# A change to a kernel

A Trainium2 kernel in raw Bass for eight cores. Each change is traced through the code before it is run; then its result is given, and at the end why.

## The inputs

From the reference program:

~~~python
kernel_name = 'mk_xattn_seq_d2_seqx_r8_d480f5'
~~~

The reference program's inputs, by name, type and shape, before any split over the cores:

~~~text
x: float32 [8, 256, 128]
ctx_1024: float32 [8, 256, 128]
fside_1x16xSxS2_0: float32 [1, 16, 256, 256]
mask_BxSxS2_bk1: bool [8, 256, 256]
mask_BxSxS2_bk0: bool [8, 256, 256]
L0_xattn_attn_2d_bias: float32 [1, 16, 256, 256]
L0_xattn_sa_wq: float32 [128, 128]
L0_xattn_sa_bq: float32 [128]
L0_xattn_sa_wk: float32 [128, 128]
L0_xattn_sa_bk: float32 [128]
L0_xattn_sa_wv: float32 [128, 128]
L0_xattn_sa_bv: float32 [128]
L0_xattn_sa_wo: float32 [128, 128]
L0_xattn_sa_bo: float32 [128]
L0_xattn_sa_g: float32 [128]
L0_xattn_sa_b: float32 [128]
L0_xattn_ca_wq: float32 [128, 128]
L0_xattn_ca_bq: float32 [128]
L0_xattn_ca_wk: float32 [128, 128]
L0_xattn_ca_bk: float32 [128]
L0_xattn_ca_wv: float32 [128, 128]
L0_xattn_ca_bv: float32 [128]
L0_xattn_ca_wo: float32 [128, 128]
L0_xattn_ca_bo: float32 [128]
L0_xattn_ca_g: float32 [128]
L0_xattn_ca_b: float32 [128]
L0_xattn_ff_w1: float32 [128, 512]
L0_xattn_ff_b1: float32 [512]
L0_xattn_ff_w2: float32 [512, 128]
L0_xattn_ff_b2: float32 [128]
L0_xattn_ff_g: float32 [128]
L0_xattn_ff_b: float32 [128]
L1_xattn_qn_w: float32 [128]
L1_xattn_qn_b: float32 [128]
L1_xattn_cn_w: float32 [128]
L1_xattn_cn_b: float32 [128]
L1_xattn_n2_w: float32 [128]
L1_xattn_n2_b: float32 [128]
L1_xattn_q_w: float32 [128, 128]
L1_xattn_kv_w: float32 [128, 256]
L1_xattn_proj_w: float32 [128, 128]
L1_xattn_proj_b: float32 [128]
L1_xattn_fc1_w: float32 [128, 512]
L1_xattn_fc1_b: float32 [512]
L1_xattn_fc2_w: float32 [512, 128]
L1_xattn_fc2_b: float32 [128]
~~~

## The kernel

This version passes the check below. Parts that the changes do not touch are left out, as marked.

~~~python
import concourse.bass as bass
from concourse import mybir
from contextlib import ExitStack
B, S, D, H, F = 8, 256, 128, 16, 512
P = 128
HD = D // H
KT = S // P
EPS = 1e-5
MASKED = -2.0 ** 100
SCALE = {"A": float(D) ** -0.5, "C": float(D) ** -0.5, "L": float(HD) ** -0.5}
CORES = 8
HALVES = S // P
NB = B * HALVES // CORES
JOBS = [("A", 0), ("C", 0), ("A", 1), ("C", 1), ("L", 0), ("L", 1)]
HG = 4
NG = H // HG
PAIR = 2
UNITS = H // PAIR
HALF_UNITS = UNITS // 2
N_UNITS = UNITS * len(JOBS)
QK = P + S
ALL, QUERIES, KEYS = slice(0, QK), slice(0, P), slice(P, QK)
PARTS = 4
Q_HI, Q_LO, K_HI, K_LO = slice(0, 2), slice(2, 4), slice(0, 4, 2), slice(1, 4, 2)
PACKS = {
# ... lines 26 to 32 left out
    "last": [("Lq", PARTS * D), ("Lo", D), ("fc1", F), ("fc2", F)],
}
UNDER = {"start1": ("last", 0), "start2": ("last", 2 * P)}
NC = F // P
COLUMN = {"Aq": 0, "Ak": 1, "Cq": 2, "Ck": 3, "b1": 4, "fc1_b": 8, "Av": 12, "Cv": 13, "gK": 14, "bK": 15,
          "gQ": 16, "bQ": 17, "gN": 18, "bN": 19, "lo_rows": 20, "q_lo": 21, "k_lo": 22,
          "first_q": 23, "first_k": 27}
VECTORS = ["Ao_b", "gA", "bA", "Co_b", "gC", "bC", "ff_b2", "gF", "bF", "Lo_b", "fc2_b"]
S_BANKS, T_BANKS, STAGE_BANKS = 3, 2, 2
LEAD_S, LEAD_M = 3, 3
N_SHIFTED = 5
N_PROBS = 2
WARM_UPS = 5
PLACES = {
    "tensor": {
        -3: [("first0", "A", 0), ("first1", "A", 0), ("first2", "A", 0)], -1: [("first3", "A", 0)],
        0.25: [("qk", "C", 0), ("v", "A", 0)], 1.25: [("v", "C", 0)], 1.5: [("qk", "A", 1)], 4.25: [("qk", "C", 1)],
        5.5: [("v", "C", 1)], 6.5: [("v", "A", 1)], 11: [("kT", "K", 0), ("fin", "A", 0)], 11.25: [("k", "L", 0)],
        12: [("oT", "A", 0)], 13.5: [("oproj", "A", 0)], 17.25: [("v", "L", 0)], 18.5: [("fin", "C", 0)],
        19.25: [("kT", "K", 1)], 20: [("oT", "C", 0), ("v", "L", 1), ("oproj", "C", 0)], 20.25: [("k", "L", 1)],
        22.25: [("ffT", "F", 0)], 23: [("ff1_1", "F", 0), ("ff1_0", "F", 0)], 24.25: [("ff2", "F", 0)],
        28.5: [("qT", "Q", 0)], 29: [("fin", "A", 1), ("q", "L", 0), ("oT", "A", 1), ("oproj", "A", 1)],
        33.25: [("fin", "C", 1)], 34.5: [("oT", "C", 1)], 35.25: [("oproj", "C", 1)], 37.25: [("ffT", "F", 1)],
        38.25: [("ff1_0", "F", 1), ("ff1_1", "F", 1)], 38.5: [("ff2", "F", 1)],
        40: [("fin", "L", 0), ("oT", "L", 0), ("qT", "Q", 1), ("q", "L", 1)], 42: [("oproj", "L", 0)],
        45.5: [("nT", "N", 0)], 47.5: [("fc1_1", "N", 0)],
        49: [("fc1_0", "N", 0), ("fin", "L", 1), ("oT", "L", 1), ("oproj", "L", 1), ("fc2", "N", 0), ("nT", "N", 1),
             ("fc1_0", "N", 1), ("fc1_1", "N", 1), ("fc2", "N", 1)],
    },
# ... lines 62 to 72 left out
    "vector": {
        -3: [("first0", "A", 0), ("first1", "A", 0), ("identity", "I", 0), ("parts0", "A", 0), ("parts1", "A", 0)],
        -2: [("first2", "A", 0), ("first3", "A", 0)], 0: [("parts2", "A", 0)],
        1: [("parts3", "A", 0), ("qk", "C", 0)], 4: [("qk", "A", 1), ("stats", "K", 0)], 6: [("qk", "C", 1)],
        8: [("norm", "K", 0)], 10: [("fin", "A", 0)], 12: [("k", "L", 0)], 13: [("oproj", "A", 0)],
        17: [("stats", "K", 1)], 18: [("norm", "K", 1)], 19: [("fin", "C", 0)],
        20: [("norm", "A", 0), ("oproj", "C", 0), ("norm", "C", 0)], 22: [("k", "L", 1), ("ff1_1", "F", 0)],
        25: [("ff2", "F", 0)], 26: [("norm", "F", 0), ("stats", "Q", 0), ("norm", "Q", 0)],
        29: [("fin", "A", 1), ("q", "L", 0), ("oproj", "A", 1)], 31: [("norm", "A", 1)], 34: [("fin", "C", 1)],
        36: [("oproj", "C", 1)], 38: [("norm", "C", 1), ("ff1_1", "F", 1), ("ff2", "F", 1), ("norm", "F", 1)],
        40: [("stats", "Q", 1), ("fin", "L", 0), ("norm", "Q", 1), ("q", "L", 1)], 43: [("oproj", "L", 0)],
        44: [("norm", "N", 0)], 48: [("fin", "L", 1)],
        49: [("oproj", "L", 1), ("norm", "N", 1), ("fc2", "N", 0), ("fc2", "N", 1)],
    },
    "gpsimd": {
        3: [("stats", "K", 0)], 11: [("resA", "A", 0)], 16: [("stats", "K", 1), ("resA", "A", 1)],
        18: [("oproj", "A", 0)], 19: [("norm", "A", 0), ("oproj", "C", 0)], 25: [("ff2", "F", 0)],
        26: [("stats", "Q", 0)], 28: [("oproj", "A", 1), ("norm", "F", 0)], 32: [("norm", "A", 1)],
        34: [("oproj", "C", 1)], 40: [("ff2", "F", 1), ("stats", "Q", 1)], 42: [("norm", "F", 1)],
        43: [("oproj", "L", 0)], 46: [("oproj", "L", 1)],
    },
}
KEEP_WARM = {("first2", "A", 0): 6, ("oproj", "C", 1): 1, ("q", "L", 1): 2, ("fc2", "N", 0): 3, ("oT", "L", 0): 5,
             ("v", "C", 1): 2, ("oproj", "L", 1): 4, ("k", "L", 0): 3, ("v", "A", 0): 3, ("oT", "L", 1): 4,
             ("fc1_0", "N", 0): 1}
TRANSFERS = [
    ("pack", "start"), ("pack", "start1"), ("row", "mask_A0"), ("pack", "start2"), ("pack", "values"), ("bias", "A", 0),
    ("bias", "A", 1), ("pack", "cross"), ("bias", "A", 2), ("bias", "A", 3), ("pack", "second"), ("row", "c0"),
    ("stack", "qk", "C", 0), ("bias", "C", 0), ("bias", "C", 1), ("bias", "C", 2), ("bias", "C", 3),
    ("stack", "qk", "A", 1), ("row", "vectors"), ("row", "x0"), ("row", "mask_A1"), ("row", "mask_L0"), ("pack", "late"),
    ("stack", "qk", "C", 1), ("row", "x1"), ("row", "c1"), ("stack", "k", "L", 0),
    ("stack", "k", "L", 1), ("row", "mask_L1"), ("pack", "last"),
]
SHIFTED_BY_SCALAR = [2, 3, 5, 11, 12, 16, 18, 19, 20, 23, 28, 31, 33, 35, 37, 39, 40, 43, 44, 46]
LEAD_A = 2
START = UNITS * JOBS.index(("L", 1))
AT_ONCE = (2 * JOBS.index(("C", 1)) + 1, 2 * JOBS.index(("L", 0)) + 1, 2 * JOBS.index(("L", 1)) + 1)
FIRST_STEP, LAST_STEP = -LEAD_S, N_UNITS + 1
IN_SCORE_BANKS = [("fc1_0", "N", 0), ("fc1_1", "N", 0)]
def agenda(engine, step):
    return PLACES[engine].get(step, [])
def number_stage_banks():
    places = PLACES["tensor"]
    uses = [use for step in sorted(places) for use in places[step] if use not in IN_SCORE_BANKS]
    return {use: (n % STAGE_BANKS, n // STAGE_BANKS) for n, use in enumerate(uses)} \
        | {use: (STAGE_BANKS + n, 0) for n, use in enumerate(IN_SCORE_BANKS)}
USES = number_stage_banks()
def unit_of(u):
    return u // UNITS, u % UNITS // HALF_UNITS, u % HALF_UNITS
def head(m, j, n):
    return (PAIR * m + n) * HG + j
def ahead(step, lead):
    units = range(step, step + lead + 1) if step == START else [step + lead]
    return [u for u in units if 0 <= u < N_UNITS and not step < START <= u]
def two_layers(nc: bass.Bass, t_packs, t_x, t_c, t_mask_a, t_mask_l, t_bias_a, t_bias_c, t_vectors, t_out):
    f32, f32r, bf16, u8 = mybir.dt.float32, mybir.dt.float32r, mybir.dt.bfloat16, mybir.dt.uint8
    ALU, ACT = mybir.AluOpType, mybir.ActivationFunctionType
    with ExitStack() as ctx:
        def sb(name, shape, dt=f32):
            return ctx.enter_context(nc.sbuf_tensor(name, shape, dt))
        def bank(name):
            return ctx.enter_context(nc.psum_tensor(name, [P, 512], f32))
        def sem(name):
            return ctx.enter_context(nc.semaphore(name))
        jobs = [f"{layer}{b}" for layer, b in JOBS]
        batches = range(NB)
        packs = {n: sb(f"pack_{n}", [P, sum(w for _, w in parts)]) for n, parts in PACKS.items() if n not in UNDER}
        packed = {}
        for n, parts in PACKS.items():
            at = 0
            if n in UNDER:
                over, first = UNDER[n]
                packs[n] = packs[over][:, first:first + sum(w for _, w in parts)]
            for part, width in parts:
                packed[part] = packs[n][:, at:at + width]
                at += width
        identity = packed["identity"]
        xT, cT = [packed[f"xT{b}"] for b in batches], [packed[f"cT{b}"] for b in batches]
        x_tok, c_tok = [sb(f"x_tok{b}", [P, D]) for b in batches], [sb(f"c_tok{b}", [P, KT, D]) for b in batches]
        mask8 = {f"{k}{b}": sb(f"mask8_{k}{b}", [P, S], u8) for k in "AL" for b in batches}
        mask = {f"{k}{b}": sb(f"mask_{k}{b}", [P, S], bf16) for k in "AL" for b in batches}
        bias = {"A": sb("bias_a", [P, UNITS, PAIR, S]), "C": sb("bias_c", [P, UNITS, PAIR, S])}
        vectors = sb("vectors", [P, len(VECTORS), D])
        identity16 = sb("identity16", [P, P], bf16)
        ones = sb("ones", [1, P])
        zeros = sb("zeros", [P, 512], bf16)
        warm_up, minus_half = sb("warm_up", [P, 1]), sb("minus_half", [P, KT])
        q_plain = {j: sb(f"q_plain_{j}", [P, P]) for j in jobs[1:] if j[0] in "AC"}
        qk_parts = {j: sb(f"qk_parts_{j}", [P, PARTS, QK], f32r) for j in jobs if j[0] in "AC"}
        for b in batches:
            qk_parts[f"L{b}"] = qk_parts[f"A{b}"]
        first_plain = packs["late"][:, 0:2 * QK].rearrange("p (n c) -> p n c", n=2)
        first_hi = packs["late"][:, 2 * QK:4 * QK].rearrange("p (n c) -> p n c", n=2).bitcast(f32r)
        q_hi = sb("q_hi", [P, NG, P], f32r)
        stacks = {j: sb(f"stacks_{j}", [P, NG, QK], f32r) for j in jobs if j[0] in "AC"}
        for b in batches:
            stacks[f"L{b}"] = stacks[f"A{b}"]
        values = {j: sb(f"values_{j}", [P, KT, H, HD + 1]) for j in jobs}
        neg_max = {j: sb(f"neg_max_{j}", [P, H]) for j in jobs}
        shifted = sb("shifted", [P, N_SHIFTED, PAIR, S])
        probsT = sb("probsT", [P, N_PROBS, HALF_UNITS, PAIR, KT, P])
        headsT = {j: sb(f"headsT_{j}", [P, NG, P]) for j in jobs}
        sums = {j: sb(f"sums_{j}", [P, H]) for j in jobs}
        inverse = {j: sb(f"inverse_{j}", [P, H]) for j in jobs}
        attended = {j: sb(f"attended_{j}", [P, H, HD]) for j in jobs}
        attendedT = {j: sb(f"attendedT_{j}", [P, P]) for j in jobs}
        residual = {j: sb(f"residual_{j}", [P, D]) for j in jobs}
        tiles = {"A": 1, "C": 1, "F": 1, "Q": 1, "K": KT, "N": 1}
        norms = [f"{k}{b}" for k in tiles for b in batches]
        summed = {n: sb(f"summed_{n}", [P, D]) for n in norms if n[0] in "ACFN"}
        stats = {n: sb(f"stats_{n}", [P, tiles[n[0]], 6]) for n in norms}
        mean_var = {n: sb(f"mean_var_{n}", [P, tiles[n[0]], 2]) for n in norms}
        rstd = {n: sb(f"rstd_{n}", [P, tiles[n[0]]]) for n in norms}
        centred = {n: sb(f"centred_{n}", [P, D]) for n in norms if n[0] in "ACF"}
# ... lines 187 to 189 left out
        base = [sb(f"base{b}", [P, D]) for b in batches]
        def vec(name):
            return vectors[:, VECTORS.index(name), :]
        def column(name, n=0):
            return packed["columns"][:, COLUMN[name] + n:COLUMN[name] + n + 1]
# ... lines 195 to 197 left out
        stage_bank = [bank(f"stage_bank{n}") for n in range(STAGE_BANKS)] + score_bank[:len(IN_SCORE_BANKS)]
        scores_ready = sem("scores_ready")
        maxima_ready = sem("maxima_ready")
        shifted_ready = sem("shifted_ready")
        shifted_ready_act = sem("shifted_ready_act")
        turned = sem("turned")
        exps_ready = sem("exps_ready")
        heads_ready = sem("heads_ready")
        heads_copied = sem("heads_copied")
        stage_filled = [sem(f"stage_filled{n}") for n in range(len(stage_bank))]
        stage_read = [sem(f"stage_read{n}") for n in range(len(stage_bank))]
        first_hi_ready = sem("first_hi_ready")
        first_stacks = sem("first_stacks")
        hi_ready = {j: sem(f"hi_ready_{j}") for j in jobs}
        stacks_in = {j: [sem(f"stacks_in_{j}{g}") for g in range(NG)] for j in jobs}
        vector_steps = sem("vector_steps")
        variance_ready = {n: sem(f"variance_ready_{n}") for n in norms}
        rstd_ready = {n: sem(f"rstd_ready_{n}") for n in norms}
        centred_ready = {n: sem(f"centred_ready_{n}") for n in norms if n[0] in "ACF"}
        normed_ready = {n: sem(f"normed_ready_{n}") for n in norms}
        residual_ready = {j: sem(f"residual_ready_{j}") for j in jobs}
        base_ready = [sem(f"base_ready{b}") for b in batches]
        mask_ready = {n: sem(f"mask_ready_{n}") for n in mask}
        const_steps = sem("const_steps")
        query_bias = sem("query_bias")
        pads_ready = sem("pads_ready")
        load = {n: sem(f"load_{n}") for n in [*PACKS, "vectors"]}
        load |= {f"{n}{b}": sem(f"load_{n}{b}") for n in ("x", "c", "mask_A", "mask_L") for b in batches}
        bias_in = {k: [sem(f"bias_in_{k}{n}") for n in range(NG)] for k in "AC"}
        stored = sem("stored")
        def stage_taken(eng, use):
            at, before = USES[use]
            eng.wait_ge(stage_read[at], before + 1)
        def stage_full(eng, use):
            at, before = USES[use]
            eng.wait_ge(stage_filled[at], before + 1)
            return stage_bank[at], stage_read[at]
        def stage_free(eng, use):
            at, before = USES[use]
            if before:
                eng.wait_ge(stage_read[at], before)
            return stage_bank[at], stage_filled[at]
        def source_of(layer, b):
            return {"A": (xT[b], xT[b]), "C": (xT[b], cT[b])}[layer] if layer != "L" \
                else (normedT[f"Q{b}"][:], normedT[f"K{b}"][:])
        def hidden_tiles(stage):
            first = int(stage[-1]) * NC // 2
            return range(first, first + NC // 2)
        def weighed_at(u):
            half, at = divmod(u - HALF_UNITS, HALF_UNITS)
            if half < 0 or half >= 2 * len(JOBS):
                return None
            if half in AT_ONCE:
                return (half, range(PAIR * KT)) if at == 0 else None
            return (half, (2 * at, 2 * at + 1)) if at < 2 else None
        def shifted_heads(u):
            by_scalar = sum(v <= u for v in SHIFTED_BY_SCALAR)
            return PAIR * (u + 1) - by_scalar, by_scalar
        def run(step):
            for u in range(FIRST_STEP, LAST_STEP + 1):
                step(u)
        block = ctx.enter_context(nc.Block())
        @block.sync
        def _(sp):
            def get(to, source, name):
                sp.dma_start(to, source).then_inc(load[name], 16)
            def pack(name):
                if name in ("late", "last"):
                    sp.wait_ge(first_stacks, NG)
                get(packs[name][:, :], t_packs[name], name)
            def load_rows(name):
                to, source = {
                    "x": (lambda b: (x_tok[b][:], t_x[b])),
                    "c": (lambda b: (c_tok[b][:], t_c[b].rearrange("(t p) d -> p t d", p=P))),
                    "mask_A": (lambda b: (mask8[f"A{b}"][:], t_mask_a[b])),
                    "mask_L": (lambda b: (mask8[f"L{b}"][:], t_mask_l[b])),
                    "vector": (lambda b: (vectors[:], t_vectors.rearrange("(a n) d -> a n d", a=1)
                                          .broadcast_to([P, len(VECTORS), D]))),
                }[name[:-1]](0 if name == "vectors" else int(name[-1]))
                get(to, source, name)
            def stack(*use):
                stage_taken(sp, use)
                cols = KEYS if use[0] == "k" else ALL
                job = f"{use[1]}{use[2]}"
                if use[1] == "L":
                    sp.wait_ge(scores_ready, UNITS * (JOBS.index(("A", use[2])) + 1))
                for g in range(NG):
                    rows = slice(g * HG * HD, (g + 1) * HG * HD)
                    sp.dma_start(stacks[job][:, g, cols].bitcast(f32), qk_parts[job][rows, :, cols].bitcast(f32))\
                        .then_inc(stacks_in[job][g], 16)
            def load_bias(k, n):
                source = {"A": t_bias_a, "C": t_bias_c}[k]
                units = slice(2 * n, 2 * n + 2)
                sp.dma_start(bias[k][:, units, :, :], source[:, units, :, :]).then_inc(bias_in[k][n], 16)
            moves = {"pack": pack, "bias": load_bias, "stack": stack, "row": load_rows}
            for what, *of in TRANSFERS:
                moves[what](*of)
            for b in batches:
                stage_taken(sp, ("fc2", "N", b))
                sp.dma_start(t_out[b], base[b][:]).then_inc(stored, 16)
            sp.wait_ge(stored, NB * 16)
        @block.tensor
        def _(pe):
            def scores(u):
                i, m, j = unit_of(u)
                (layer, b), job = JOBS[i], jobs[i]
                out = score_bank[u % S_BANKS]
                if j == 0:
                    if layer == "L" and m == 0:
                        stage_taken(pe, ("q", layer, b))
                    for n in range(PAIR):
                        if i == 0:
                            pe.wait_ge(first_stacks, PAIR * m + n + 1)
                            continue
                        pe.wait_ge(stacks_in[job][PAIR * m + n], 16)
                if u >= S_BANKS:
                    pe.wait_ge(maxima_ready, PAIR * (u - S_BANKS + 1))
                if layer == "A":
                    if m == j == 0:
                        pe.wait_ge(const_steps, 4)
                        pe.wait_ge(mask_ready[job], 1)
                    pe.matmul(out[:], identity16[:], mask[job][:].unsqueeze(1).broadcast_to([P, PAIR, S]),
                              start=True, stop=False, skip_group_check=True)
                rows = slice(32 * j, 32 * j + 32)
                for n in range(PAIR):
                    g = PAIR * m + n
                    last = pe.matmul(out[:, n * S:(n + 1) * S], stacks[job][rows, g, 0:P], stacks[job][rows, g, P:QK],
                                     start=layer != "A", stop=True, skip_group_check=True)
                last.then_inc(scores_ready, 1)
            def turn(u):
                out = turn_bank[u % T_BANKS]
                by_pool, by_scalar = shifted_heads(u)
                pe.wait_ge(shifted_ready, by_pool)
                if u in SHIFTED_BY_SCALAR:
                    pe.wait_ge(shifted_ready_act, by_scalar)
                if u >= T_BANKS:
                    pe.wait_ge(exps_ready, u - T_BANKS + 1)
                for n in range(PAIR):
                    for kt in range(KT):
                        at = (n * KT + kt) * P
                        last = pe.transpose(out[:, at:at + P], shifted[:, u % N_SHIFTED, n, kt * P:(kt + 1) * P],
                                            identity)
                last.then_inc(turned, 1)
            def weigh_values(half, parts):
                i, m = divmod(half, 2)
                job = jobs[i]
                if 0 in parts:
                    pe.wait_ge(exps_ready, HALF_UNITS * (half + 1))
                    if half >= 2:
                        pe.wait_ge(heads_copied, half - 1)
                    if m == 0:
                        if i == 0:
                            pe.wait_ge(pads_ready, len(jobs) + 2)
                        stage_taken(pe, ("v", *JOBS[i]))
                for part in parts:
# ... lines 353 to 376 left out
            def project_first(out, g):
                for cols, which in ((QUERIES, "q"), (KEYS, "k")):
                    last = pe.matmul(out[:, cols], packed[f"{which}{g}"], xT[0][:, 0:cols.stop - cols.start],
                                     start=True, stop=True)
                return last
            def transposes(out, sources):
                for n, source in enumerate(sources):
                    last = pe.transpose(out[:, n * P:(n + 1) * P], source, identity)
                return last
            def dense(use):
# ... lines 387 to 396 left out
                if stage.startswith("first"):
                    pe.wait_ge(load["start"], 16)
                    if stage != "first0":
                        pe.wait_ge(load["start1" if stage == "first1" else "start2"], 16)
                elif stage in ("qk", "v") and k in "AC":
                    pe.wait_ge(load["start" if b == 0 else "second"], 16)
                    if k == "C":
                        pe.wait_ge(load["cross"], 16)
# ... lines 405 to 409 left out
                elif stage == "fin":
                    pe.wait_ge(heads_copied, 2 * JOBS.index((k, b)) + 2)
                elif stage in ("kT", "qT", "nT", "ffT"):
                    norm = f"C{b}" if stage == "ffT" else name
                    pe.wait_ge(normed_ready[norm], 1)
                else:
# ... lines 416 to 418 left out
                    for use_before in before[stage]:
                        stage_taken(pe, use_before)
                    pe.wait_ge(load["last" if k in "LN" else "late"], 16)
                if stage in ("qk", "q", "k", "v"):
                    last = project(out, use)
# ... lines 424 to 466 left out
        def _(dve):
            steps = [0]
            def noted(instruction):
                instruction.then_inc(vector_steps, 1)
                steps[0] += 1
            def settled():
                dve.wait_ge(vector_steps, steps[0])
            def maximum(u):
                i, m, j = unit_of(u)
                (layer, b), job = JOBS[i], jobs[i]
                if layer in "AC" and b == 0 and j % 2 == 0:
                    dve.wait_ge(bias_in[layer][u % UNITS // 2], 16)
                if layer == "L" and m == j == 0:
                    dve.wait_ge(mask_ready[job], 1)
                if u >= N_SHIFTED:
                    dve.wait_ge(turned, u - N_SHIFTED + 1)
                dve.wait_ge(scores_ready, u + 1)
                for n in range(PAIR):
                    h = head(m, j, n)
                    dve.tensor_tensor_reduce(
                        out=shifted[:, u % N_SHIFTED, n, :], in0=score_bank[u % S_BANKS][:, n * S:(n + 1) * S],
                        in1=mask[job][:] if layer == "L" else bias[layer][:, u % UNITS, n, :],
                        scale=-1.0, scalar=3.0e38, op0=ALU.add, op1=ALU.min,
                        accum_out=neg_max[job][:, h:h + 1]).then_inc(maxima_ready, 1)
            def rows_of(name):
                k, b = name[0], int(name[1:])
                if k == "K":
                    return lambda t: c_tok[b][:, t, :]
                return lambda t: normed[f"F{b}"][:, 0, :] if k == "Q" else summed[name][:]
# ... lines 496 to 508 left out
            def normalise(name):
                k = name[0]
                dve.wait_ge(rstd_ready[name], 1)
                if k in "ACF":
                    dve.wait_ge(centred_ready[name], 1)
                    last = dve.scalar_tensor_tensor(out=normed[name][:, 0, :], in0=centred[name][:], scalar=rstd[name][:],
                                                    in1=vec("b" + k), op0=ALU.mult, op1=ALU.add)
                else:
                    for t in range(tiles[k]):
                        last = dve.tensor_scalar(normed[name][:, t, :], rows_of(name)(t), mean_var[name][:, t, 0:1],
                                                 rstd[name][:, t:t + 1], ALU.subtract, ALU.mult)
                last.then_inc(normed_ready[name], 1)
            def dense(use):
                stage, k, b = use
                name = f"{k}{b}"
                if stage in ("qk", "k"):
# ... lines 525 to 527 left out
                    if stage == "qk":
                        dve.wait_ge(hi_ready[name], 1)
                        dve.tensor_tensor(parts[:, Q_LO, QUERIES],
                                          q_plain[name][:].unsqueeze(1).broadcast_to([P, 2, P]),
                                          parts[:, Q_HI, QUERIES].bitcast(f32), op=ALU.subtract)
                    dve.wait_ge(hi_ready[name], 2 if stage == "qk" else 1)
                    keys = source[:, KEYS].unsqueeze(1).broadcast_to([P, 2, S])
                    to, hi = parts[:, K_LO, KEYS], parts[:, K_HI, KEYS].bitcast(f32)
# ... lines 536 to 541 left out
                elif stage.startswith("first"):
                    g = int(stage[-1])
                    source, read = stage_full(dve, use)
                    if g == 0:
                        dve.wait_ge(query_bias, 1)
                    plain = first_plain[:, g % 2, :]
                    dve.tensor_scalar(plain[:, QUERIES], source[:, QUERIES], SCALE[k], column("first_q", g), ALU.mult,
                                      ALU.add)
                    dve.tensor_scalar(plain[:, KEYS], source[:, KEYS], column("first_k", g), None, ALU.add)\
                        .then_inc(read, 1)
                elif stage == "identity":
                    dve.wait_ge(load["values"], 16)
                    dve.tensor_copy(identity16[:], identity).then_inc(const_steps, 1)
                elif stage.startswith("parts"):
                    g = int(stage[-1])
                    stage_taken(dve, (f"first{g}", k, b))
                    dve.wait_ge(first_hi_ready, g + 1)
                    dve.tensor_tensor(stacks[name][:, g, :], first_plain[:, g % 2, :],
                                      first_hi[:, g % 2, :].bitcast(f32), op=ALU.subtract).then_inc(first_stacks, 1)
                elif stage == "q":
                    at, _ = USES[use]
                    dve.wait_ge(hi_ready[name], 2)
                    dve.wait_ge(scores_ready, UNITS * (JOBS.index(("A", b)) + 1))
                    dve.scalar_tensor_tensor(out=stacks[name][:, :, QUERIES],
                                             in0=stage_bank[at][:].rearrange("p (g q) -> p g q", g=NG),
                                             scalar=SCALE[k], in1=q_hi[:].bitcast(f32), op0=ALU.mult,
                                             op1=ALU.subtract).then_inc(stage_read[at], 1)
                elif stage == "fin":
                    source, read = stage_full(dve, use)
                    rows = source[:].rearrange("p (h c) -> p h c", h=H)
                    weighed = rows[:, :, HD]
                    if k == "A":
                        noted(dve.scalar_tensor_tensor(out=sums[name][:], in0=neg_max[name][:], scalar=-MASKED / 2,
                                                       in1=weighed, op0=ALU.is_lt, op1=ALU.mult))
                        settled()
                        weighed = sums[name][:]
                    noted(dve.reciprocal(inverse[name][:], weighed))
                    settled()
                    dve.tensor_tensor(attended[name][:], rows[:, :, 0:HD],
                                      inverse[name][:].unsqueeze(2).broadcast_to([P, H, HD]), op=ALU.mult)\
                        .then_inc(read, 1)
                elif stage == "oproj":
                    source, read = stage_full(dve, use)
                    dve.wait_ge(residual_ready[name], 1)
                    norm = f"N{b}" if k == "L" else name
                    total = dve.tensor_tensor(summed[norm][:], source[:, 0:D], residual[name][:], op=ALU.add)
                    total.then_inc(read, 1)
                    stage_taken(dve, use)
                    if k == "A" and b == 0:
                        dve.wait_ge(load["vectors"], 16)
                    statistics(norm)
# ... lines 593 to 598 left out
                elif stage == "ff2":
                    source, read = stage_full(dve, use)
                    dve.wait_ge(normed_ready[f"C{b}"], 1)
                    dve.scalar_tensor_tensor(out=summed[name][:], in0=source[:, 0:D], scalar=0.0,
                                             in1=normed[f"C{b}"][:, 0, :], op0=ALU.max, op1=ALU.add).then_inc(read, 1)
                    stage_taken(dve, use)
                    statistics(name)
                elif stage == "stats":
                    if k == "Q":
                        dve.wait_ge(normed_ready[f"F{b}"], 1)
                    else:
                        dve.wait_ge(load[f"c{b}"], 16)
                    statistics(name)
                elif stage == "norm":
                    normalise(name)
                elif stage == "fc2":
                    source, read = stage_full(dve, use)
                    dve.wait_ge(base_ready[b], 1)
                    dve.tensor_tensor(base[b][:], source[:, 0:D], base[b][:], op=ALU.add).then_inc(read, 1)
            def step(u):
                for use in agenda("vector", u):
                    dense(use)
                for v in ahead(u, LEAD_M):
                    maximum(v)
            dve.memset(zeros[:], 0.0).then_inc(const_steps, 1)
            dve.memset(ones[:], 1.0).then_inc(const_steps, 1)
            dve.memset(head_bank[:], 0.0).then_inc(const_steps, 1)
            dve.wait_ge(load["start"], 16)
            for name, count in (("first_q", NG), ("Aq", 1), ("Cq", 1)):
                at = packed["columns"][:, COLUMN[name]:COLUMN[name] + count]
                dve.tensor_scalar(at, at, SCALE["A"], None, ALU.mult).then_inc(query_bias, 1)
            run(step)
        @block.scalar
        def _(act):
            def exponentials(u):
                half, j = divmod(u, HALF_UNITS)
                act.wait_ge(turned, u + 1)
                if j == 0 and half >= N_PROBS:
                    act.wait_ge(heads_ready, half - N_PROBS + 1)
                act.activation(probsT[:, half % N_PROBS, j, :, :, :].rearrange("p n t q -> p (n t q)"),
                               turn_bank[u % T_BANKS][:], ACT.Exp).then_inc(exps_ready, 1)
            def shift(u):
                i, m, j = unit_of(u)
                h = head(m, j, 1)
                at = shifted[:, u % N_SHIFTED, 1, :]
                act.wait_ge(maxima_ready, PAIR * (u + 1))
                act.activation(at, at, ACT.Identity, bias=neg_max[jobs[i]][:, h:h + 1], scale=-1.0)\
                    .then_inc(shifted_ready_act, 1)
            def copy_heads(half):
                i, m = divmod(half, 2)
                groups = slice(PAIR * m, PAIR * (m + 1))
                act.wait_ge(heads_ready, half + 1)
                act.activation(headsT[jobs[i]][:, groups, :].rearrange("p g q -> p (g q)"),
                               head_bank[:, PAIR * m * P:PAIR * (m + 1) * P], ACT.Copy).then_inc(heads_copied, 1)
            def dense(use):
                stage, k, b = use
                name = f"{k}{b}"
                if stage in ("qk", "k"):
                    source, _ = stage_full(act, use)
                    if k == "L" and b:
                        for g in range(NG):
                            act.wait_ge(stacks_in[f"A{b}"][g], 16)
                    keys = source[:, KEYS].unsqueeze(1).broadcast_to([P, 2, S])
                    to = qk_parts[name][:, K_HI, KEYS]
                    if k == "L":
                        act.activation(to, keys, ACT.Copy).then_inc(hi_ready[name], 1)
                    else:
                        act.wait_ge(query_bias, 3)
                        queries = source[:, QUERIES]
                        act.activation(q_plain[name][:], queries, ACT.Identity, bias=column(k + "q"), scale=SCALE[k])
                        act.activation(qk_parts[name][:, Q_HI, QUERIES], queries.unsqueeze(1).broadcast_to([P, 2, P]),
                                       ACT.Identity, bias=column(k + "q"), scale=SCALE[k]).then_inc(hi_ready[name], 1)
                        act.activation(to, keys, ACT.Identity, bias=column(k + "k")).then_inc(hi_ready[name], 1)
                elif stage.startswith("parts"):
                    g = int(stage[-1])
                    stage_taken(act, (f"first{g}", k, b))
                    if g >= 2:
                        act.wait_ge(first_stacks, g - 1)
# ... lines 677 to 715 left out
            def step(u):
# ... lines 717 to 723 left out
                if u >= 0:
# ... lines 725 to 728 left out
                    for use in agenda("scalar", u + 0.5):
                        dense(use)
                    if weighed_at(u) and PAIR * KT - 1 in weighed_at(u)[1] and u != START:
                        copy_heads(weighed_at(u)[0])
            act.wait_ge(pads_ready, 1)
            act.activation(warm_up[:], warm_up[:], ACT.Exp)
            act.wait_ge(load["start"], 16)
            run(step)
        @block.gpsimd
        def _(pool):
            def shift(u):
                i, m, j = unit_of(u)
                for n in range(1 if u in SHIFTED_BY_SCALAR else PAIR):
                    h = head(m, j, n)
                    at = shifted[:, u % N_SHIFTED, n, :]
                    pool.wait_ge(maxima_ready, PAIR * u + n + 1)
                    pool.tensor_scalar(at, at, -1.0, neg_max[jobs[i]][:, h:h + 1], ALU.mult, ALU.add)\
                        .then_inc(shifted_ready, 1)
            def inverse_root(name):
                pool.wait_ge(variance_ready[name], 1)
                pool.tensor_tensor(rstd[name][:], mean_var[name][:, :, 1], minus_half[:, 0:tiles[name[0]]], op=ALU.pow)\
                    .then_inc(rstd_ready[name], 1)
            def dense(use):
                stage, k, b = use
                name = f"{k}{b}"
                if stage == "oproj":
                    inverse_root(f"N{b}" if k == "L" else name)
                    if k == "L":
                        pool.tensor_tensor(base[b][:], summed[f"N{b}"][:], vec("fc2_b"), op=ALU.add)\
                            .then_inc(base_ready[b], 1)
                elif stage in ("stats", "ff2"):
                    inverse_root(name)
                elif stage == "norm" and k in "AF":
                    job, its_bias = {"A": (f"C{b}", "Co_b"), "F": (f"L{b}", "Lo_b")}[k]
                    pool.wait_ge(normed_ready[name], 1)
                    pool.tensor_tensor(residual[job][:], normed[name][:, 0, :], vec(its_bias), op=ALU.add)\
                        .then_inc(residual_ready[job], 1)
                elif stage == "resA":
                    pool.wait_ge(load[f"x{b}"], 16)
                    pool.wait_ge(load["vectors"], 16)
                    pool.tensor_tensor(residual[name][:], x_tok[b][:], vec("Ao_b"), op=ALU.add)\
                        .then_inc(residual_ready[name], 1)
                elif stage == "widen":
                    widen(k, b)
            def widen(k, b):
                name = f"{k}{b}"
                pool.wait_ge(load[f"mask_{name}"], 16)
                pool.tensor_scalar(mask[name][:], mask8[name][:], MASKED, None, ALU.mult).then_inc(mask_ready[name], 1)
            def step(u):
                for use in agenda("gpsimd", u):
                    dense(use)
                for v in ahead(u, LEAD_M):
                    shift(v)
            pool.memset(warm_up[:], 0.0).then_inc(pads_ready, 1)
            pool.memset(minus_half[:], -0.5).then_inc(pads_ready, 1)
            for job in jobs:
                pool.memset(values[job][:, :, :, HD:HD + 1], 1.0).then_inc(pads_ready, 1)
            pool.wait_ge(pads_ready, len(jobs) + 2)
            widen("A", 0)
            run(step)
def kernel(**inputs):
    import numpy as np
    import concourse.bacc as bacc
    from concourse.bass_utils import run_bass_kernel_spmd
    a = {k: np.asarray(v) for k, v in inputs.items()}
    l0, l1 = "L0_xattn_", "L1_xattn_"
    kv = a[l1 + "kv_w"]
    def by_rows(w):
        return w.reshape(F // P, P, D).transpose(1, 0, 2).reshape(P, F)
    names = [l0 + n for n in ("sa_bq", "sa_bk", "ca_bq", "ca_bk", "ff_b1")] + [l1 + "fc1_b"] \
        + [l0 + n for n in ("sa_bv", "ca_bv")] + [l1 + n for n in ("cn_w", "cn_b", "qn_w", "qn_b", "n2_w", "n2_b")]
    part = np.arange(P) % PARTS
    lo_parts = [np.where(lo, at, 0.0).astype(np.float32)[None]
                for lo, at in ((part >= PARTS // 2, SCALE["L"]), (part >= PARTS // 2, 1.0), (part % 2 == 1, 1.0))]
    by_group = [np.repeat(a[l0 + n], PARTS).reshape(NG, P) for n in ("sa_bq", "sa_bk")]
    columns = np.concatenate([a[n].reshape(-1, P) for n in names] + lo_parts + by_group, axis=0).T
    rows = {"Ao_b": l0 + "sa_bo", "Co_b": l0 + "ca_bo", "Lo_b": l1 + "proj_b", "gA": l0 + "sa_g", "bA": l0 + "sa_b",
            "gC": l0 + "ca_g", "bC": l0 + "ca_b", "gF": l0 + "ff_g", "bF": l0 + "ff_b", "ff_b2": l0 + "ff_b2",
            "fc2_b": l1 + "fc2_b"}
    parts = {"columns": columns, "identity": np.eye(P, dtype=np.float32), "Lk": kv[:, :D], "Lv": kv[:, D:],
             "Lq": np.repeat(a[l1 + "q_w"], PARTS, axis=1), "Lo": a[l1 + "proj_w"], "w1": a[l0 + "ff_w1"],
             "w2": by_rows(a[l0 + "ff_w2"]), "fc1": a[l1 + "fc1_w"], "fc2": by_rows(a[l1 + "fc2_w"])}
    parts |= {k + n: a[f"{l0}{layer}_w{n}"] for k, layer in (("A", "sa"), ("C", "ca")) for n in "qkvo"}
    for g in range(NG):
        heads = slice(g * HG * HD, (g + 1) * HG * HD)
        parts |= {f"{n}{g}": np.repeat(a[f"{l0}sa_w{n}"][:, heads], PARTS, axis=1) for n in "qk"}
    vectors = np.stack([a[rows[n]] for n in VECTORS])
    def own_first(array, half, axis):
        parts = np.split(array, HALVES, axis=axis)
        return np.concatenate(parts[half:] + parts[:half], axis=axis)
    def by_units(array):
        return array.reshape(2, PAIR, HG, P, S).transpose(3, 0, 2, 1, 4).reshape(P, UNITS, PAIR, S)
    in_maps = []
    for core in range(CORES):
        first, half = core // HALVES * NB, core % HALVES
        own, q = slice(first, first + NB), slice(half * P, (half + 1) * P)
        for b in range(NB):
            parts[f"xT{b}"] = own_first(a["x"][first + b].T, half, 1)
            parts[f"cT{b}"] = a["ctx_1024"][first + b].T
        arrays = {"pack_" + n: np.concatenate([parts[part] for part, _ in members], axis=1)
                  for n, members in PACKS.items()}
        arrays |= {
            "x": a["x"][own, q], "c": a["ctx_1024"][own],
            "mask_self": own_first(a["mask_BxSxS2_bk1"][own, q], half, 2), "mask_cross": a["mask_BxSxS2_bk0"][own, q],
            "bias_self": by_units(own_first(a["fside_1x16xSxS2_0"][0][:, q], half, 2)),
            "bias_cross": by_units(a[l0 + "attn_2d_bias"][0][:, q]), "vectors": vectors,
        }
        in_maps.append({"in_" + n: np.ascontiguousarray(v) for n, v in arrays.items()})
    nc = bacc.Bacc("TRN2", target_bir_lowering=False, num_devices=CORES)
    args = [nc.dram_tensor(n, v.shape, mybir.dt.from_np(v.dtype), kind="ExternalInput").ap()
            for n, v in in_maps[0].items()]
    out = nc.dram_tensor("out", (NB, P, D), mybir.dt.float32, kind="ExternalOutput").ap()
    two_layers(nc, dict(zip(PACKS, args)), *args[len(PACKS):], out)
    r = run_bass_kernel_spmd(nc, in_maps, core_ids=list(range(CORES)))
    out = np.empty((B, S, D), dtype=np.float32)
    for core in range(CORES):
        first, half = core // HALVES * NB, core % HALVES
        out[first:first + NB, half * P:(half + 1) * P] = r.results[core]["out"]
    return out
~~~

## The check

Each version is built for the chip and then run in the instruction-level simulator with its race detector on. The run must end, and the outputs must be finite and agree with the reference within bounds. A version can fail by a data race, a semaphore race, a deadlock, NaN or inf, wrong values, a read of memory that it has not written, or a refusal by the build. The simulator fills memory that was never written with NaN and refuses most reads of bytes that still belong to an earlier tile.

## Change 1, to the kernel above

~~~diff
--- before.py
+++ after.py
@@ -85,7 +85,10 @@
         49: [("oproj", "L", 1), ("norm", "N", 1), ("fc2", "N", 0), ("fc2", "N", 1)],
     },
     "gpsimd": {
-        3: [("stats", "K", 0)], 11: [("resA", "A", 0)], 16: [("stats", "K", 1), ("resA", "A", 1)],
+        3: [("stats", "K", 0)], 9: [("apart0", "A", 1)], 10: [("apart1", "A", 1)],
+        11: [("apart2", "A", 1), ("resA", "A", 0)], 12: [("apart3", "A", 1)], 13: [("apart0", "C", 1)],
+        14: [("apart1", "C", 1)], 15: [("apart2", "C", 1)],
+        16: [("apart3", "C", 1), ("stats", "K", 1), ("resA", "A", 1)],
         18: [("oproj", "A", 0)], 19: [("norm", "A", 0), ("oproj", "C", 0)], 25: [("ff2", "F", 0)],
         26: [("stats", "Q", 0)], 28: [("oproj", "A", 1), ("norm", "F", 0)], 32: [("norm", "A", 1)],
         34: [("oproj", "C", 1)], 40: [("ff2", "F", 1), ("stats", "Q", 1)], 42: [("norm", "F", 1)],
@@ -106,7 +109,8 @@
 SHIFTED_BY_SCALAR = [2, 3, 5, 11, 12, 16, 18, 19, 20, 23, 28, 31, 33, 35, 37, 39, 40, 43, 44, 46]
 LEAD_A = 2
 START = UNITS * JOBS.index(("L", 1))
-AT_ONCE = (2 * JOBS.index(("C", 1)) + 1, 2 * JOBS.index(("L", 0)) + 1, 2 * JOBS.index(("L", 1)) + 1)
+AT_ONCE = range(2 * len(JOBS))
+FIRST_APART, APART = 2, 2
 FIRST_STEP, LAST_STEP = -LEAD_S, N_UNITS + 1
 IN_SCORE_BANKS = [("fc1_0", "N", 0), ("fc1_1", "N", 0)]
 def agenda(engine, step):
@@ -167,6 +171,8 @@
         stacks = {j: sb(f"stacks_{j}", [P, NG, QK], f32r) for j in jobs if j[0] in "AC"}
         for b in batches:
             stacks[f"L{b}"] = stacks[f"A{b}"]
+        apart = [sb(f"queries_apart{n}", [P, NG, HG, P], f32r) for n in range(APART)]
+        queries_apart = {j: apart[n % APART] for n, j in enumerate(jobs[FIRST_APART:])}
         values = {j: sb(f"values_{j}", [P, KT, H, HD + 1]) for j in jobs}
         neg_max = {j: sb(f"neg_max_{j}", [P, H]) for j in jobs}
         shifted = sb("shifted", [P, N_SHIFTED, PAIR, S])
@@ -221,6 +227,8 @@
         const_steps = sem("const_steps")
         query_bias = sem("query_bias")
         pads_ready = sem("pads_ready")
+        zeros_ready = sem("zeros_ready")
+        apart_ready = {j: sem(f"apart_ready_{j}") for j in jobs[FIRST_APART:]}
         load = {n: sem(f"load_{n}") for n in [*PACKS, "vectors"]}
         load |= {f"{n}{b}": sem(f"load_{n}{b}") for n in ("x", "c", "mask_A", "mask_L") for b in batches}
         bias_in = {k: [sem(f"bias_in_{k}{n}") for n in range(NG)] for k in "AC"}
@@ -303,13 +311,18 @@
                 (layer, b), job = JOBS[i], jobs[i]
                 out = score_bank[u % S_BANKS]
                 if j == 0:
-                    if layer == "L" and m == 0:
-                        stage_taken(pe, ("q", layer, b))
+                    if i == FIRST_APART:
+                        pe.wait_ge(zeros_ready, APART)
                     for n in range(PAIR):
                         if i == 0:
                             pe.wait_ge(first_stacks, PAIR * m + n + 1)
                             continue
                         pe.wait_ge(stacks_in[job][PAIR * m + n], 16)
+                if i >= FIRST_APART and m == 0:
+                    if layer == "L" and j == HG - 1:
+                        stage_taken(pe, ("q", layer, b))
+                    else:
+                        pe.wait_ge(apart_ready[job], j + 1)
                 if u >= S_BANKS:
                     pe.wait_ge(maxima_ready, PAIR * (u - S_BANKS + 1))
                 if layer == "A":
@@ -321,7 +334,11 @@
                 rows = slice(32 * j, 32 * j + 32)
                 for n in range(PAIR):
                     g = PAIR * m + n
-                    last = pe.matmul(out[:, n * S:(n + 1) * S], stacks[job][rows, g, 0:P], stacks[job][rows, g, P:QK],
+                    if i < FIRST_APART:
+                        query, key = stacks[job][rows, g, QUERIES], stacks[job][rows, g, KEYS]
+                    else:
+                        query, key = queries_apart[job][:, g, j, :], stacks[job][:, g, KEYS]
+                    last = pe.matmul(out[:, n * S:(n + 1) * S], query, key,
                                      start=layer != "A", stop=True, skip_group_check=True)
                 last.then_inc(scores_ready, 1)
             def turn(u):
@@ -561,11 +578,15 @@
                 elif stage == "q":
                     at, _ = USES[use]
                     dve.wait_ge(hi_ready[name], 2)
-                    dve.wait_ge(scores_ready, UNITS * (JOBS.index(("A", b)) + 1))
-                    dve.scalar_tensor_tensor(out=stacks[name][:, :, QUERIES],
-                                             in0=stage_bank[at][:].rearrange("p (g q) -> p g q", g=NG),
-                                             scalar=SCALE[k], in1=q_hi[:].bitcast(f32), op0=ALU.mult,
-                                             op1=ALU.subtract).then_inc(stage_read[at], 1)
+                    dve.wait_ge(zeros_ready, APART)
+                    dve.wait_ge(scores_ready, UNITS * (jobs.index(name) - APART + 1))
+                    for j in range(HG):
+                        rows = slice(32 * j, 32 * j + 32)
+                        dve.scalar_tensor_tensor(out=queries_apart[name][rows, :, j, :],
+                                                 in0=stage_bank[at][rows, :].rearrange("p (g q) -> p g q", g=NG),
+                                                 scalar=SCALE[k], in1=q_hi[rows, :, :].bitcast(f32), op0=ALU.mult,
+                                                 op1=ALU.subtract)\
+                            .then_inc(stage_read[at] if j == HG - 1 else apart_ready[name], 1)
                 elif stage == "fin":
                     source, read = stage_full(dve, use)
                     rows = source[:].rearrange("p (h c) -> p h c", h=H)
@@ -744,6 +765,12 @@
                     pool.wait_ge(maxima_ready, PAIR * u + n + 1)
                     pool.tensor_scalar(at, at, -1.0, neg_max[jobs[i]][:, h:h + 1], ALU.mult, ALU.add)\
                         .then_inc(shifted_ready, 1)
+            def set_apart(job, j):
+                for g in range(NG):
+                    pool.wait_ge(stacks_in[job][g], 16)
+                rows = slice(32 * j, 32 * j + 32)
+                pool.tensor_copy(queries_apart[job][rows, :, j, :], stacks[job][rows, :, QUERIES].bitcast(f32))\
+                    .then_inc(apart_ready[job], 1)
             def inverse_root(name):
                 pool.wait_ge(variance_ready[name], 1)
                 pool.tensor_tensor(rstd[name][:], mean_var[name][:, :, 1], minus_half[:, 0:tiles[name[0]]], op=ALU.pow)\
@@ -770,6 +797,8 @@
                         .then_inc(residual_ready[name], 1)
                 elif stage == "widen":
                     widen(k, b)
+                elif stage.startswith("apart"):
+                    set_apart(name, int(stage[-1]))
             def widen(k, b):
                 name = f"{k}{b}"
                 pool.wait_ge(load[f"mask_{name}"], 16)
@@ -785,6 +814,9 @@
                 pool.memset(values[job][:, :, :, HD:HD + 1], 1.0).then_inc(pads_ready, 1)
             pool.wait_ge(pads_ready, len(jobs) + 2)
             widen("A", 0)
+            for n in range(APART):
+                pool.memset(apart[n][:].bitcast(f32), 0.0).then_inc(zeros_ready, 1)
+            pool.wait_ge(zeros_ready, APART)
             run(step)
 def kernel(**inputs):
     import numpy as np
~~~

### Trace

1. Hunks in order.
   - `PLACES["gpsimd"]` gains `apart0..3` for A1 (steps 9 to 12) and C1 (steps 13 to 16).
   - `AT_ONCE` becomes all 12 halves. `FIRST_APART, APART = 2, 2`.
   - Two SBUF buffers `queries_apart{n}` of `[P, NG, HG, P]` f32r are added.
   - Semaphores `zeros_ready` and `apart_ready[j]` are added.
   - `scores` changes its waits and, from job 2, its operands.
   - DVE stage `q` writes four row blocks of `queries_apart`.
   - Pool gains `set_apart`, its dispatch, and two memsets with a wait.

2. Mapping of the buffers. `jobs` is A0, C0, A1, C1, L0, L1. `enumerate(jobs[2:])` with `n % 2` gives A1 and L0 buffer 0, and C1 and L1 buffer 1. The four dictionary entries share two allocations.

3. Is there a write over a buffer still being read? L0 stage `q` waits `scores_ready >= UNITS * (4 - 2 + 1)` = 24, which covers units 0 to 23, so all of A1 (16 to 23). L1 waits for 32, which covers C1 (24 to 31). `last.then_inc(scores_ready, 1)` sits on the matmul, and PE matmuls complete in program order. The reuse is ordered.

4. Who writes the zeros? Pool memsets both buffers with `zeros_ready` and waits for 2 before `run(step)`. Job 2 on PE has `pe.wait_ge(zeros_ready, APART)` at j = 0, and the DVE `q` has the same wait. Each later writer touches only rows 32j to 32j+31 of index j, so the off-diagonal blocks remain zero. For j = 1, query rows outside 32..63 are zero, so the 128-row contraction equals the former 32-row one, provided the key rows are finite. All stack rows arrive by DMA under `stacks_in`, and PE waits for 16 on each g of its half. That holds.

5. `apart_ready` counts. For A1 unit 16 (m=0, j=0) PE waits 1; unit 19 (j=3) waits 4. The increments come from `set_apart(job, 0..3)`, all on Pool. Could a count of 1 be met by another block? Each Q7 core handles its own partitions and may run ahead, but the instruction's completion increment needs all eight cores. A later copy's completion needs those same cores, which take instructions in order, so it cannot precede an earlier one. For m = 1 PE has already passed count 4. For L, DVE increments 1, 2, 3 on its strict FIFO and the fourth write increments `stage_read[at]`; PE takes `stage_taken(("q", ...))` at j = 3. These counts match.

6. Does the removed wait at j = 0 for L lose anything? The old `stage_taken` covered the query write. The new `apart_ready[job] >= 1` covers block j = 0, the only block read then. Keys still have `stacks_in`. `stack("k", "L", b)` writes KEYS only, while `set_apart` reads QUERIES of A1 and C1; nothing overwrites those now. No race appears here.

7. Could Pool stall in a cycle? At step 9 `set_apart("A1", 0)` waits on the A1 stack DMAs. These follow `stage_taken` for `qk A 1`, which DVE handles at step 4. PE needs A1 queries for unit 16, issued at step 13 with `LEAD_S = 3`. Pool at step 9 has already shifted unit 11, so nothing that A1 `qk` needs hangs on the blocked Pool. C1 blocks sit at 13 to 16 and PE scores unit 24 at step 21. The SP queue before C1's stack waits only on `first_stacks` and earlier stage reads. No cycle is found in the printed lines.

8. `AT_ONCE`: `weighed_at(4*(half+1))` returns parts 0 to 3 and later positions return None. Half 0 falls at u = 4, half 1 at u = 8. Part 0 already carried the wait `exps_ready >= 4*(half+1)`, so no earlier exponentials are required. `copy_heads` fires where part 3 is present, once per half. `fin A 0` at step 11 waits `heads_copied >= 2`, and half 1 is at 8. The remaining body of `weigh_values` is left out.

9. Operands. DVE `in0` is PSUM, `in1` is `q_hi[rows]`, and output and inputs start at the same partition. Pool copies are SBUF to SBUF. The new matmul has K = 128, M = 128 and 256 output columns. All are legal as printed.

10. SBUF space: each new buffer is 4·4·128·4 = 8192 bytes per partition, together 16384, and nothing is freed. Printed buffers in bytes:
   - x_tok 1024, c_tok 2048, mask8 1024, mask 2048, bias 32768, vectors 5632, identity16 256, ones 512, zeros 1024: 46336.
   - q_plain 1536, qk_parts 24576, q_hi 2048, stacks 24576: running 99072.
   - values 13056, neg_max 384, shifted 10240, probsT 16384, headsT 12288: 151424.
   - sums and inverse 768, attended, attendedT and residual 9216, summed 4096, stats, mean_var, rstd about 500, centred 3072, base 1024: about 170100.

11. Packs. Lines 26 to 32 are left out, but the host's `parts` name the members, and only `start1` and `start2` lie under `last`.
   - `last` is 1664 columns, 6656 bytes.
   - columns (31), identity, xT0, q0 and k0 take about 2684.
   - Aq, Ak, Av, Ao, Cq, Ck, Cv, Co, Lk, Lv, w1, w2, cT0, xT1 and cT1 are 3072 columns, 12288 bytes.

   The running total is about 191730.

12. Lines 187 to 189 are left out, yet `normed[name][:, t, :]` is written for 12 norms holding 14 tiles of 512 bytes, 7168 if separate. That gives about 198900 before the change and about 215280 after it, without `normedT` or the hidden activations.

13. The limit: the Trainium skill's SBUF page gives 224 KiB active less a 16 KiB DMA-descriptor scratch, about 208 KiB. The sum after the change exceeds it by about 2.3 KB already. With plausible `normedT` (3072 to 4096) and hidden tiles (8192), the old kernel stands near 211200, just inside, and the new one near 227600, far outside. Does anything shrink to make room? The diff removes no `sb(...)`; `q_hi`, `stacks` and `qk_parts` keep their sizes. The overlays `UNDER` and `first_plain` inside `late` also fit a kernel already near 208 KiB.

14. Weighing. Synchronisation, counts and the zero-padded product all close. The one fault found is space, met at allocation, before any simulation. The residual doubt is the unseen allocation lines and whether the carveout is in force; against all 224 KiB (229376 bytes) the estimate would just fit. The forecast is that the build refuses the kernel for lack of SBUF.

Verdict before the run: the build refuses it (chance of passing: 27 in 100).

### Result

The version was refused by the build.

~~~text
AssertionError: ran out of SBUF while allocating tensor normedT_K1 (dt.float32[128, 256]); need 1024B, have 864B (base=228480, top=229344)
  line 873, in kernel: two_layers(nc, dict(zip(PACKS, args)), *args[len(PACKS):], out)
  line 194, in two_layers: normedT = {n: sb(f"normedT_{n}", [P, tiles[n[0]] * P]) for n in norms if n[0] in "CQKN"}
  line 136, in sb: return ctx.enter_context(nc.sbuf_tensor(name, shape, dt))
~~~

## Trying a fix

Steps 10 to 14 found this shortage, though the carveout is not in force: with `apart` adding 16384 bytes, `normedT_K1` needs 1024 and has 864 (229344 - 228480). A repair must also house what follows. Dead `headsT` buffers and `qk_parts_A0`, unused by A0, can give way.

~~~diff
--- before.py
+++ after.py
@@ -163,7 +163,8 @@
         warm_up, minus_half = sb("warm_up", [P, 1]), sb("minus_half", [P, KT])
         q_plain = {j: sb(f"q_plain_{j}", [P, P]) for j in jobs[1:] if j[0] in "AC"}
-        qk_parts = {j: sb(f"qk_parts_{j}", [P, PARTS, QK], f32r) for j in jobs if j[0] in "AC"}
-        for b in batches:
-            qk_parts[f"L{b}"] = qk_parts[f"A{b}"]
+        qk_parts = {j: sb(f"qk_parts_{j}", [P, PARTS, QK], f32r) for j in jobs[1:] if j[0] in "AC"}
+        parts_before = {"L0": "C0", "L1": "A1"}
+        for j, owner in parts_before.items():
+            qk_parts[j] = qk_parts[owner]
         first_plain = packs["late"][:, 0:2 * QK].rearrange("p (n c) -> p n c", n=2)
         first_hi = packs["late"][:, 2 * QK:4 * QK].rearrange("p (n c) -> p n c", n=2).bitcast(f32r)
@@ -178,5 +179,6 @@
         shifted = sb("shifted", [P, N_SHIFTED, PAIR, S])
         probsT = sb("probsT", [P, N_PROBS, HALF_UNITS, PAIR, KT, P])
-        headsT = {j: sb(f"headsT_{j}", [P, NG, P]) for j in jobs}
+        turned_heads = [sb(f"headsT{n}", [P, NG, P]) for n in range(2)]
+        headsT = {j: turned_heads[n % 2] for n, j in enumerate(jobs)}
         sums = {j: sb(f"sums_{j}", [P, H]) for j in jobs}
         inverse = {j: sb(f"inverse_{j}", [P, H]) for j in jobs}
@@ -677,7 +679,7 @@
                 if stage in ("qk", "k"):
                     source, _ = stage_full(act, use)
-                    if k == "L" and b:
+                    if k == "L":
                         for g in range(NG):
-                            act.wait_ge(stacks_in[f"A{b}"][g], 16)
+                            act.wait_ge(stacks_in[parts_before[name]][g], 16)
                     keys = source[:, KEYS].unsqueeze(1).broadcast_to([P, 2, S])
                     to = qk_parts[name][:, K_HI, KEYS]
~~~

Four `headsT` buffers free 8192 bytes and `qk_parts_A0` 6144, together 14336. Counting `normedT` and `base` and likely 8192 bytes of hidden tiles, about 10400 are needed. Each `fin` precedes, on the tensor queue, the `heads_ready` that lets its buffer be rewritten; L0 keys wait for the C0 stack transfers. The risks are a left-out allocation larger than estimated, an unseen use of `qk_parts_A0`, and a fault in the change that the build refusal hid. Chance of passing: 77 in 100.

The patched version failed with a data race.

~~~text
RaceCondition: Serialization hazard (Pool instruction with Q7 core 2 reading SBUF partitions 32-47 then Pool instruction with Q7 core 0 reading SBUF partitions 32-47): the earlier instruction is Pool instruction #39 and engine Pool is only synchronized with Pool instructions through #32 when the current instruction issues; two Q7 cores both reading, or both writing, the same 16 SBUF partitions at the same time can corrupt data and hang the Pool engine (seen on trn2 hardware). Make the Pool engine wait for the earlier instruction's completion before it issues the current one.
Earlier instruction:
[cut]
~~~

### A second try, on top of the first

The first try's cause was right: the space fault is gone, and one it hid shows. The message, cut after "Earlier instruction:", sets core 2 against core 0 on partitions 32-47. Pool cores are counted from the operand's start partition, so core 2 serves those rows in full-height instructions, such as `shift`; core 0 serves them in `set_apart(job, 1)`, whose `rows` start at 32. Pool was synchronized only through #32, not #39: `set_apart` waits on `stacks_in`, not on Pool's own last instruction. The change's `pool.tensor_copy` set this off; blocks 2 and 3, and every full-height instruction after a block, share the slip. A repair can order each alternation or take the row blocks off Pool. Moving all eight copies to Vector mends every place, without a Pool wait around each.

~~~diff
--- before.py
+++ after.py
@@ -75,5 +75,8 @@
         -2: [("first2", "A", 0), ("first3", "A", 0)], 0: [("parts2", "A", 0)],
         1: [("parts3", "A", 0), ("qk", "C", 0)], 4: [("qk", "A", 1), ("stats", "K", 0)], 6: [("qk", "C", 1)],
-        8: [("norm", "K", 0)], 10: [("fin", "A", 0)], 12: [("k", "L", 0)], 13: [("oproj", "A", 0)],
+        8: [("norm", "K", 0)], 9: [("apart0", "A", 1)], 10: [("apart1", "A", 1), ("fin", "A", 0)],
+        11: [("apart2", "A", 1)], 12: [("apart3", "A", 1), ("k", "L", 0)],
+        13: [("apart0", "C", 1), ("oproj", "A", 0)], 14: [("apart1", "C", 1)],
+        15: [("apart2", "C", 1)], 16: [("apart3", "C", 1)],
         17: [("stats", "K", 1)], 18: [("norm", "K", 1)], 19: [("fin", "C", 0)],
         20: [("norm", "A", 0), ("oproj", "C", 0), ("norm", "C", 0)], 22: [("k", "L", 1), ("ff1_1", "F", 0)],
@@ -86,8 +89,5 @@
     },
     "gpsimd": {
-        3: [("stats", "K", 0)], 9: [("apart0", "A", 1)], 10: [("apart1", "A", 1)],
-        11: [("apart2", "A", 1), ("resA", "A", 0)], 12: [("apart3", "A", 1)], 13: [("apart0", "C", 1)],
-        14: [("apart1", "C", 1)], 15: [("apart2", "C", 1)],
-        16: [("apart3", "C", 1), ("stats", "K", 1), ("resA", "A", 1)],
+        3: [("stats", "K", 0)], 11: [("resA", "A", 0)], 16: [("stats", "K", 1), ("resA", "A", 1)],
         18: [("oproj", "A", 0)], 19: [("norm", "A", 0), ("oproj", "C", 0)], 25: [("ff2", "F", 0)],
         26: [("stats", "Q", 0)], 28: [("oproj", "A", 1), ("norm", "F", 0)], 32: [("norm", "A", 1)],
@@ -590,4 +590,12 @@
                                                  op1=ALU.subtract)\
                             .then_inc(stage_read[at] if j == HG - 1 else apart_ready[name], 1)
+                elif stage.startswith("apart"):
+                    j = int(stage[-1])
+                    dve.wait_ge(zeros_ready, APART)
+                    for g in range(NG):
+                        dve.wait_ge(stacks_in[name][g], 16)
+                    rows = slice(32 * j, 32 * j + 32)
+                    dve.tensor_copy(queries_apart[name][rows, :, j, :], stacks[name][rows, :, QUERIES].bitcast(f32))\
+                        .then_inc(apart_ready[name], 1)
                 elif stage == "fin":
                     source, read = stage_full(dve, use)
@@ -768,10 +776,4 @@
                     pool.tensor_scalar(at, at, -1.0, neg_max[jobs[i]][:, h:h + 1], ALU.mult, ALU.add)\
                         .then_inc(shifted_ready, 1)
-            def set_apart(job, j):
-                for g in range(NG):
-                    pool.wait_ge(stacks_in[job][g], 16)
-                rows = slice(32 * j, 32 * j + 32)
-                pool.tensor_copy(queries_apart[job][rows, :, j, :], stacks[job][rows, :, QUERIES].bitcast(f32))\
-                    .then_inc(apart_ready[job], 1)
             def inverse_root(name):
                 pool.wait_ge(variance_ready[name], 1)
@@ -800,6 +802,4 @@
                 elif stage == "widen":
                     widen(k, b)
-                elif stage.startswith("apart"):
-                    set_apart(name, int(stage[-1]))
             def widen(k, b):
                 name = f"{k}{b}"
~~~

Pool then runs only operands that start at partition 0, so each core keeps its sixteen partitions. Vector waits for `zeros_ready` and the stack transfers, and its increments keep `apart_ready` at 1 to 4. The stacks depend on Vector work of steps 1, 4 and 6, before the copies at 9 to 16, so no cycle is seen. The space total is unchanged. Remaining risks are a fault later in the run, perhaps in the shared `headsT` or `qk_parts`, and left-out branches. Chance of passing: 80 in 100.

The patched version passed the check.

The run confirms the shared buffers and the Vector copies together, not singly, nor the kernel on a chip. The patch cures both faults; Pool's share of the copies is given up.

"the carveout is not in force" does not follow: the shapes allocated before `normedT_K1`, with `normed` taken as 7168, sum to about 211190 bytes, some 17290 short of the base, which agrees better with the 16384 bytes lying below the tensors. "every full-height instruction after a block" is false after block 0, which starts at partition 0. The hidden tiles were guessed over left-out lines.

## Why change 1 failed

Allocations may not pass the top that the message gives; before the change no `apart` buffers took space. The skill page's 208 KiB is consistent with that top if the 16 KiB scratch lies below the first tensor, which is likely but not printed.

The second fault's rule is the detector's: two Q7 cores may not both read, or both write, the same 16 partitions at once, so Pool must wait for its earlier instruction when another core takes them over. Before the change the printed Pool instructions all started at partition 0, so each group of 16 kept one core.

On a chip. The build refuses this version, so no program exists and nothing reaches a chip.

The trace in hindsight. Steps 10 and 13 decided the refusal: 16384 bytes added, nothing freed.
- Step 10: "values 13056" is false. HD + 1 is 9, so six buffers of 2 x 16 x 9 x 4 = 1152 make 6912. "151424" becomes 145280, and "about 170100" becomes about 163960.
- Steps 11 and 12 inherit it: about 185590, then 192760 before and 209140 after.
- Step 13: "exceeds it by about 2.3 KB already" is therefore false, since 209140 is below about 212,800. "plausible `normedT` (3072 to 4096)" is 5120 from the printed line. Adding that gives about 214260, over again. The hidden tiles, and so "211200" and "227600", were guesses over left-out lines.
- Step 5: "Each Q7 core handles its own partitions" fails for `set_apart` with j above 0, because the cores are counted from the operand's start partition.
- Step 14: "Synchronisation, counts and the zero-padded product all close" is false for the synchronisation, and "The one fault found is space" left the Pool hazard unseen. The first try's run showed it. The patched version passed with the counts and the product as the change made them.

To carry over. When a change adds large SBUF buffers and frees none, sum every allocation in bytes from the shapes, recomputing each factor such as HD + 1, and compare with the usable size before tracing semaphores. Then, for each new Pool instruction, compare its start partition and its rows with those of the earlier Pool instructions not yet waited for: where a different start puts another core on 16 partitions that both instructions read, or both write, Pool must first wait for the earlier one. Different starts on separate rows, such as blocks 0 and 1, do not clash with each other.
